# A change to a kernel

A Trainium2 kernel in raw Bass. Each change is traced through the code before it is run; then its result is given, and at the end why.

## The inputs

From the reference program:

~~~python
kernel_name = 'mk_early_fusion_d2_tok_img1024_r4_3ce176'
~~~

The reference program's inputs, by name, type and shape:

~~~text
x: float32 [8, 64, 256, 4]
txt: float32 [8, 32, 256]
L0_tok_Wq_w: float32 [64, 64]
L0_tok_Wq_b: float32 [64]
L0_tok_Wk_w: float32 [64, 64]
L0_tok_Wk_b: float32 [64]
L0_tok_Wv_w: float32 [64, 64]
L0_tok_Wv_b: float32 [64]
L0_tok_w_bias: float32 [256, 256]
L0_tok_out_w: float32 [256, 256]
L0_tok_out_b: float32 [256]
L0_tok_ln_g: float32 [256]
L0_tok_ln_b: float32 [256]
L0_tok_local_mask: bool [256, 256]
L0_attn_W_Q: float32 [512, 256]
L0_attn_W_K: float32 [512, 256]
L0_attn_W_V: float32 [512, 256]
L0_attn_W_g_w: float32 [512, 256]
L0_attn_W_g_b: float32 [512]
L0_attn_W_O: float32 [256, 512]
L0_attn_decay_log: float32 [8]
L0_ffn_weight: float32 [256, 256]
L1_attn_w_qkv: float32 [768, 256]
L1_attn_w_conv1: float32 [256]
L1_ffn_gate_w: float32 [8, 256]
L1_ffn_W1: float32 [8, 384, 256]
L1_ffn_W2: float32 [8, 256, 192]
L1_ffn_Ws1: float32 [768, 256]
L1_ffn_Ws2: float32 [256, 384]
~~~

## The kernel

This version passes the check below. Parts that the changes do not touch are left out, as marked.

~~~python
import itertools
from contextlib import ExitStack
import concourse.bass as bass
from concourse import mybir
F32 = mybir.dt.float32
F32R = mybir.dt.float32r
BF16 = mybir.dt.bfloat16
U8 = mybir.dt.uint8
U32 = mybir.dt.uint32
ALU = mybir.AluOpType
ACT = mybir.ActivationFunctionType
AX = mybir.AxisListType
P = 128
# ... lines 14 to 17 left out
NT = 3
# ... lines 19 to 21 left out
NI = B * T // P
# ... lines 23 to 26 left out
E, HE, HS = 8, 192, 384
# ... lines 28 to 35 left out
DP = 4
DW = T // DP
HB = B // 2
HI = NI // 2
ORDER = [*range(0, 2 * HB), 2 * B, *range(2 * HB, 2 * B), 2 * B + 1]
def ge(eng, sem, value):
    if isinstance(value, int) and value <= 0:
        return
    eng.wait_ge(sem, value)
# ... lines 45 to 69 left out
def token_mixer(nc, g, ins):
    with ExitStack() as ctx:
        def sb(name, shape, dt=F32):
            return ctx.enter_context(nc.sbuf_tensor(name, shape, dt))
        def sem(name):
            return ctx.enter_context(nc.semaphore(name))
        ps = g["ps"]
        hres = g["hres"]
# ... lines 78 to 279 left out
        def _(act):
            act.wait_ge(y_steps, 2)
            nc.scalar.activation(ewt[:], maskf[:], ACT.Exp).then_inc(ew_ready, 1)
            def rates():
                act.wait_ge(gam_in, 16)
                nc.scalar.activation(gam[:], draw[:], ACT.Exp, scale=-1.0).then_inc(gam_steps, 1)
# ... lines 286 to 293 left out
            def exps(b):
# ... lines 295 to 300 left out
                nc.scalar.activation(heads(eq[:, b % 2]), part(0), ACT.Exp, scale=-1.0).then_inc(exps_done, 1)
# ... lines 302 to 410 left out
                nc.gpsimd.tensor_tensor(rstd[:], ve[:], g["mhalf"][:, 0:2].rearrange("p (t a) -> p t a", a=1),
                                        ALU.pow).then_inc(rstd_done, 1)
# ... lines 413 to 464 left out
def norm_stats(nc, step, tiles, stats, mv, ve, tick, var_done, nmu=None):
# ... lines 466 to 474 left out
    nc.vector.tensor_scalar(ve[:, 0:len(tiles)], mv[:, 0:len(tiles), 1:2], LN_EPS, None, ALU.add).then_inc(var_done, 1)
def text_rows(b):
    return slice(TXT * (b % NQ), TXT * (b % NQ) + TXT)
# ... lines 478 to 485 left out
def rows_sums(nc, g, dve, b):
    r = g["rows"]
    step = Steps(dve, r["ln_steps"], 2 * b)
    tiles = [g["hres"][:, 2 * b + t, :] for t in range(2)]
    if starts(b):
        tiles.append(g["hres"][:, text_tile(b), :])
# ... lines 492 to 505 left out
def rows_norm(nc, g, act, b):
# ... lines 507 to 509 left out
    for t in range(NT if starts(b) else 2):
        last = nc.scalar.activation(r["xn"][:, t, :] if t < 2 else r["xn_text"][:],
                                    g["hres"][:, 2 * b + t if t < 2 else text_tile(b), :], ACT.Identity,
                                    bias=r["shift"][:, t, :], scale=r["rstd"][:, t, :])
    last.then_inc(r["xn_done"], 1)
def rows_turn(nc, g, pe, b):
    r, ps, ident = g["rows"], g["ps"], g["ident"]
    xn, xn_text = r["xn"], r["xn_text"]
    pe.wait_ge(r["xn_done"], b + 1)
    if b >= 2:
        pe.wait_ge(r["lo_done"], b)
    q = text_rows(b)
    for fc in range(FC):
        bank = rows_bank(b) + fc
        for t in range(2):
            nc.tensor.transpose(ps[:, bank, t * P:(t + 1) * P], xn[:, t, fc * P:(fc + 1) * P], ident[:])
        if starts(b):
            nc.tensor.transpose(ps[:, bank, T:T + P], xn_text[:, fc * P:(fc + 1) * P], ident[:])
        mm = nc.tensor.transpose(ps[:, bank, L:T], xn_text[q, fc * P:(fc + 1) * P], ident[q, q])
# ... lines 529 to 533 left out
def rows_split(nc, g, dve, b):
    r, n = g["rows"], rows_bank(b)
    dve.wait_ge(r["hi_done"], b + 1)
    nc.vector.tensor_tensor(r["x_lo"][:, b % 2, :, 0:width(b)], g["ps"][:, n:n + 2, 0:width(b)],
                            r["x_hi"][:, b % 2, :, 0:width(b)].bitcast(F32), ALU.subtract).then_inc(r["lo_done"], 1)
# ... lines 539 to 542 left out
def attention_and_ffn(nc, g, ins):
    with ExitStack() as ctx:
        def sb(name, shape, dt=F32):
            return ctx.enter_context(nc.sbuf_tensor(name, shape, dt))
        def sem(name):
            return ctx.enter_context(nc.semaphore(name))
        ps, hres, ident = g["ps"], g["hres"], g["ident"]
        wa_hi, wa_lo = g["wa_hi"], g["wa_lo"]
        x3, mine, agr, ags = g["x3"], g["mine"], g["agr"], g["ags"]
# ... lines 552 to 555 left out
        warm = sb("b_warm", [P, 1])
# ... lines 557 to 577 left out
        spread = sb("b_spread", [P, DP, P])
# ... lines 579 to 599 left out
        junk = g["wo"][:, 0:NT, :]
# ... lines 601 to 619 left out
        lo_done = g["rows"]["lo_done"]
# ... lines 621 to 632 left out
        spread_done = sem("b_spread_done")
# ... lines 634 to 689 left out
        def bank(j):
            return 4 * (j % 2)
        LAST = B - 1
        parts = range(LAST, LAST + NT)
        last_tiles = (2 * LAST, 2 * LAST + 1, text_tile(LAST))
        def unit(u):
            if u >= LAST:
                return [last_tiles[u - LAST]]
            return [2 * u, 2 * u + 1] + ([text_tile(u)] if ends(u) else [])
        def slots(u):
            return slice(u - LAST, u - LAST + 1) if u >= LAST else slice(0, len(unit(u)))
        def columns(u, first):
            n = len(unit(u)) * D
            if u >= LAST:
                return ps[:, first[u - LAST], 0:n]
# ... lines 705 to 712 left out
        def q_turn(u):
            bank = (0, 1, 2)[u - LAST] if u >= LAST else 2
            return ps[:, bank, :].bitcast(BF16)[:, 0:len(unit(u)) * D]
        def out_rows(b, t):
            return ps[:, 3, 0:D] if b == LAST and t else ps[:, 6, t * D:t * D + D]
        def whole_units(u):
            return min(u, LAST)
        def is_batch(b):
            return 0 <= b < B
        def is_unit(u):
            return 0 <= u < LAST
# ... lines 724 to 745 left out
        def _(pe):
# ... lines 747 to 762 left out
            def value_rows(b, tiles):
                cols = slice(2 * DA, 3 * DA)
                for t in tiles:
# ... lines 766 to 771 left out
            def projections(b):
                pe.wait_ge(lo_done, b + 1)
# ... lines 774 to 780 left out
                pe.wait_ge(lo_done, min(b + 2, B))
# ... lines 782 to 805 left out
            def spread_out(b):
                pe.wait_ge(gate_read, 2 * (b + 1))
                pe.wait_ge(rd_done, b + 1)
                for c in range(DP):
                    for j in (0, 2, 3):
                        rows = slice(QR * j, QR * j + QR)
                        mm = nc.tensor.matmul(ps[:, (4, None, 5, 7)[j], c * DW:(c + 1) * DW], spread[rows, c, :],
                                              rd[rows, :], start=True, stop=True)
                        if c == DP - 1 and j:
                            mm.then_inc(spread_done, 1)
                pe.wait_ge(spread_done, 3 * b + 1)
                for c in range(DP):
                    first = T + c % 2 * DW
                    mm = nc.tensor.matmul(ps[:, 4 + c // 2, first:first + DW], spread[QR:2 * QR, c, :], rd[QR:2 * QR, :],
                                          start=True, stop=True)
                mm.then_inc(spread_done, 1)
            def scores(b, j):
# ... lines 823 to 829 left out
                for s in range(NT):
                    m, n = ROWS[s], WIDTHS[s]
                    keys = slice(0, P) if s < 2 else text_rows(b)
                    for r in range(2):
                        rows = slice(DK * r, DK * r + DK)
                        mm = nc.tensor.matmul(ps[keys, bank(j) + r, col:col + n],
# ... lines 836 to 839 left out
            def values(b, j):
# ... lines 841 to 845 left out
                for s in range(NT):
                    n = WIDTHS[s]
                    keys = slice(0, P) if s < 2 else text_rows(b)
# ... lines 849 to 921 left out
            def first_half():
                pe.wait_ge(ag_done, HB)
                pe.wait_ge(masked, NP * B)
                pe.wait_ge(kv_in, 16 * 3)
                yield from agent_products(nc, g, g["e"][0], 0, pe)
            chain = first_half()
            for b in steps:
# ... lines 929 to 942 left out
                if b == LAST:
# ... lines 944 to 954 left out
                    ternary(u)
                    next(chain)
                if is_batch(b):
# ... lines 958 to 965 stand in the diff
                    denominators(b + 1)
                    scores(b + 1, 0)
                    spread_out(b + 1)
                if is_batch(b):
                    output(b, 1)
                    if b == LAST:
# ... lines 972 to 991 left out
            for u in (*range(HB, LAST), *parts):
                late_sums(u)
        @block.scalar
        def _(act):
            def tables():
                act.wait_ge(tables_done, 1)
                nc.scalar.copy(spread[:].rearrange("p c f -> p (c f)"), ps[:, 7, 0:DP * P]).then_inc(tables_done, 1)
            def exps(b, i):
                act.wait_ge(qk_done, NP * b + i + 1)
                ge(act, phi_done, NP * b + i - 1)
                nc.scalar.activation(ex[:, i % 2], ps[:, group(i):group(i) + 2, 0:T], ACT.Exp)
# ... lines 1003 to 1033 left out
            def round_y_text(b):
                nc.scalar.copy(y_hi_text[:, :, text_rows(b)], yt[:, :, L:T]).then_inc(y_hi_done, 1)
            def unit_norm(u):
                act.wait_ge(f_rstd_done, 2 * u + 2)
                for t, i in enumerate(unit(u)):
                    last = nc.scalar.activation(f_xn[:, slots(u)][:, t, :], hres[:, i, :], ACT.Identity,
# ... lines 1040 to 1053 left out
            def agent_norm(u):
                act.wait_ge(rstd3_done, 2 * u + 2)
                for t, i in enumerate(unit(u)):
                    last = nc.scalar.activation(x3[:, i, :], hres[:, i, :], ACT.Identity,
# ... lines 1058 to 1060 left out
            for b in steps:
# ... lines 1062 to 1092 left out
                if b == LAST:
# ... lines 1094 to 1096 left out
                if is_batch(n):
                    gates(n, 0)
                    gates(n, 1)
                    nc.scalar.activation(warm[:], g["gam"][:, 0:1], ACT.Exp)
# ... lines 1101 to 1116 left out
            agent_norm(LAST - 1)
# ... lines 1118 to 1129 left out
        def _(dve):
# ... lines 1131 to 1151 left out
            def split_y(b):
                dve.wait_ge(y_hi_done, (NP + 1) * (b + 1))
                q = text_rows(b)
                nc.vector.tensor_tensor(y_lo_text[:, :, q], yt[:, :, L:T], y_hi_text[:, :, q].bitcast(F32), ALU.subtract)
                nc.vector.tensor_tensor(y_lo[:], yt[:, :, 0:L], y_hi[:].bitcast(F32), ALU.subtract).then_inc(y_lo_done, 1)
            def mask(b, j):
                dve.wait_ge(score_done, NP * b + j + 1)
                ge(dve, num_done, NP * b + j - 1)
                nc.vector.tensor_tensor(a[:, j % 2], ps[:, bank(j):bank(j) + 2, 0:AW],
# ... lines 1161 to 1176 left out
            def invert(b):
                step = Steps(dve, den_steps, b)
                dve.wait_ge(den_done, b + 1)
                ge(dve, spread_done, 3 * b)
                step(nc.vector.tensor_scalar(rd[:], ps[:, 7, 0:DW], ATT_EPS, None, ALU.add))
                nc.vector.reciprocal(rd[:], rd[:]).then_inc(rd_done, 1)
            def divide(b):
                dve.wait_ge(gate_read, 2 * (b + 1))
                dve.wait_ge(spread_done, 3 * b + 2)
                nc.vector.tensor_tensor(sg[:, 3, :], ps[:, 7, 0:T], sg[:, 3, :], ALU.mult).then_inc(sg_done, 1)
                dve.wait_ge(spread_done, 3 * b + 3)
# ... lines 1188 to 1191 left out
            def residual_tile(b, t):
                r = hres[:, 2 * b + t, :]
# ... lines 1194 to 1198 left out
            def residual_text(b):
                dve.wait_ge(wo_done, wo_count(b + 1))
                r = hres[:, text_tile(b), :]
                nc.vector.tensor_tensor(r, ps[:, 2, 0:D], r, ALU.add).then_inc(res_done, 1)
            def ffn_weights():
# ... lines 1204 to 1207 left out
                for q in range(NQ):
                    nc.vector.tensor_copy(g["fold"][text_rows(q), :], ident[text_rows(q), text_rows(q)])
# ... lines 1210 to 1235 left out
            def unit_sums(u):
                step = Steps(dve, f_ln_steps, 2 * u)
                dve.wait_ge(res_done, res_count(u + 1) if u < LAST else res_count(LAST) + 1 + u - LAST)
                ge(dve, f_rstd_done, 2 * whole_units(u))
                norm_stats(nc, step, [hres[:, i, :] for i in unit(u)], f_stats[:, slots(u)], f_mv[:, slots(u)],
# ... lines 1241 to 1259 left out
            def add(u):
                dve.wait_ge(ff_done, u + 1)
                for t, i in enumerate(unit(u)):
                    r = hres[:, i, :]
# ... lines 1264 to 1267 left out
            def agent_norm_sums(u):
# ... lines 1269 to 1271 left out
                norm_stats(nc, step, [hres[:, i, :] for i in unit(u)], stats3[:, slots(u)], mv3[:, slots(u)],
                           ve3[:, slots(u)], tick, var3_done, nmu3[:, slots(u)])
            def agents(u):
                dve.wait_ge(x3_done, u + 1)
                for t, i in enumerate(unit(u)):
                    last = nc.vector.tensor_tensor_reduce(junk[:, slots(u)][:, t, :], x3[:, i, :], ub[:], 1.0, 0.0,
# ... lines 1278 to 1288 left out
            for b in steps:
# ... lines 1290 to 1311 left out
                if b == LAST:
# ... lines 1313 to 1315 left out
                if b == LAST:
# ... lines 1317 to 1321 left out
                if b == LAST:
# ... lines 1323 to 1329 left out
                if b == LAST:
# ... lines 1331 to 1335 left out
                if b == LAST:
# ... lines 1337 to 1343 left out
                if b == LAST:
# ... lines 1345 to 1355 left out
            for t, u in enumerate((one, two)):
                dve.wait_ge(wo_done, wo_count(LAST) + 1 + t)
                residual_tile(LAST, t).then_inc(res_done, 1)
                unit_sums(u)
                next(chain)
            agent_norm_sums(LAST - 1)
            next(chain)
            residual_text(LAST)
# ... lines 1364 to 1369 left out
            agents(LAST - 2)
# ... lines 1371 to 1379 left out
            agents(LAST - 1)
# ... lines 1381 to 1386 left out
        def _(pool):
            def powers(out, in_, s):
                return nc.gpsimd.tensor_tensor(out[:, s], in_[:, s], g["mhalf"][:, s].rearrange(
# ... lines 1390 to 1418 left out
            for b in steps:
                u, n = b - 1, b + 1
                if b == LAST:
# ... lines 1422 to 1444 left out
            agent_root(LAST - 1)
# ... lines 1446 to 1448 left out
def agent_tensors(nc, g, ctx, h):
    def sb(name, shape):
        return ctx.enter_context(nc.sbuf_tensor(f"e{h}_{name}", shape, F32))
    return {
        "junk": sb("junk", [P, 4, D]), "wide": sb("wide", [P, 3, FC, P]), "sel": sb("sel", [P, HB, P]),
        "sel_text": sb("sel_text", [P, P]), "arow": sb("arow", [P, D]), "mx": sb("mx", [P, 2]),
        "ex": sb("ex", [P, D]), "su": sb("su", [P, 2]), "rs": sb("rs", [P, 2]), "diag": sb("diag", [HB, HB]),
        "w8": sb("w8", [P, D]), "score": sb("score", [P, HI]), "score_text": sb("score_text", [P, HB]),
        "pr": sb("pr", [HB, T]), "pr_text": sb("pr_text", [HB, NQ, TXT]), "pxs": sb("pxs", [P, D]),
    }
# ... lines 1459 to 1464 stand in the diff
    return AV * h + n
def act_count(h, n):
    return DIAG * h + n
def half_tiles(h):
    return ORDER[HI * h:HI * h + HI]
def agent_sums(nc, g, h, bank, tiles):
    for i in tiles:
        n = half_tiles(h).index(i)
        mm = nc.tensor.matmul(g["ps"][text_rows(n), bank, 0:D], g["ags"][:, i, :], g["x3"][:, i, :], start=n < NQ,
                              stop=n >= HI - NQ)
    return mm
# ... lines 1476 to 1491 stand in the diff
    ps, ident, fold, kv = g["ps"], g["ident"], g["fold"], g["kv"]
    pe_done, dve_done, act_done, sums_read = g["pe_done"], g["dve_done"], g["act_done"], g["sums_read"]
    acol, attn_t, px = (e["wide"][:, i] for i in range(3))
    if h == 0:
        agent_sums(nc, g, h, 4, half_tiles(h)).then_inc(pe_done, 1)
        yield
    pe.wait_ge(sums_read, 2 * h + 1)
    for c in range(FC):
        mm = nc.tensor.matmul(ps[:, 5, c * B:(c + 1) * B], e["arow"][:, c * P:(c + 1) * P], fold[:, 0:B],
                              start=True, stop=True)
    mm.then_inc(pe_done, 1)
    yield
    pe.wait_ge(sums_read, 2 * h + 2)
    for c in range(FC):
        mm = nc.tensor.matmul(ps[:, 4, 0:D], acol[:, c, :], kv[:, 0, c, :], start=c == 0, stop=c == FC - 1)
    mm.then_inc(pe_done, 1)
    yield
    pe.wait_ge(act_done, act_count(h, EXPED))
    for c in range(FC):
        mm = nc.tensor.transpose(ps[:, 5, c * B:(c + 1) * B], e["ex"][0:B, c * P:(c + 1) * P], ident[0:B, 0:B])
    mm.then_inc(pe_done, 1)
    yield
    pe.wait_ge(dve_done, dve_count(h, ATTN))
    for c in range(FC):
        mm = nc.tensor.matmul(ps[:, 4, 0:D], attn_t[:, c, :], kv[:, 1, c, :], start=c == 0, stop=c == FC - 1)
    mm.then_inc(pe_done, 1)
# ... lines 1518 to 1527 stand in the diff
        nc.tensor.transpose(ps[0:HB, 5, t * P:t * P + P], e["score"][:, t:2 * HB:2], ident[:])
    pe.wait_ge(act_done, act_count(h, TEXT))
    nc.tensor.matmul(ps[0:HB, 5, L:T], e["score_text"][:], fold[:], start=True, stop=True).then_inc(pe_done, 1)
    yield
    pe.wait_ge(act_done, act_count(h, DIAG))
    for t in range(2):
        nc.tensor.matmul(ps[:, 4, t * HB:(t + 1) * HB], e["pr"][:, t * P:t * P + P], e["diag"][:], start=True, stop=True)
    nc.tensor.matmul(ps[:, 4, 2 * HB:3 * HB], e["pr_text"][:].rearrange("b q r -> b (q r)"), e["diag"][:],
                     start=True, stop=True).then_inc(pe_done, 1)
    yield
    pe.wait_ge(dve_done, dve_count(h, PT))
    agent_sums(nc, g, h, 5, half_tiles(h)).then_inc(pe_done, 1)
    yield
    pe.wait_ge(dve_done, dve_count(h, PXS))
    for c in range(FC):
        mm = nc.tensor.matmul(ps[:, 4, c * B:(c + 1) * B], e["pxs"][:, c * P:(c + 1) * P], fold[:, 0:B],
                              start=True, stop=True)
    mm.then_inc(pe_done, 1)
    yield
    pe.wait_ge(dve_done, dve_count(h, PX))
    for c in range(FC):
        mm = nc.tensor.matmul(ps[:, 5, 0:D], px[:, c, :], kv[:, 2, c, :], start=c == 0, stop=c == FC - 1)
    mm.then_inc(pe_done, 1)
    yield
def agent_exps(nc, g, e, h, act):
    ps, act_done, dve_done = g["ps"], g["act_done"], g["dve_done"]
    act.wait_ge(dve_done, dve_count(h, MAXED))
    nc.scalar.activation(e["ex"][:], ps[:, 4, 0:D], ACT.Exp, bias=e["mx"][:, 0:1], accum_out=e["su"][:, 0:1]
                         ).then_inc(act_done, 1)
    nc.scalar.activation(g["tok"][:, h, :], g["tok"][:, h, :], ACT.Exp).then_inc(act_done, 1)
    yield
    own, text = slice(HB * h, HB * h + HB), 2 * B + h
    act.wait_ge(g["scored"], HI * h + HI)
    nc.scalar.activation(e["score_text"][:], g["mine"][:, text, own], ACT.Identity, scale=e["score"][:, 2 * HB:HI]
                         ).then_inc(act_done, 1)
    yield
    act.wait_ge(dve_done, dve_count(h, SCORES_MAXED))
    nc.scalar.activation(e["pr"][:], ps[0:HB, 5, 0:T], ACT.Exp, bias=e["mx"][0:HB, 1:2],
                         accum_out=e["su"][0:HB, 1:2]).then_inc(act_done, 1)
    act.wait_ge(act_done, act_count(h, PR))
    nc.scalar.copy(e["pr_text"][:], e["pr"][:, L:T].rearrange("b (a r) -> b a r", a=1).to_broadcast([HB, NQ, TXT])
                   ).then_inc(act_done, 1)
    yield
    act.wait_ge(dve_done, dve_count(h, SCORES_RS))
    nc.scalar.activation(e["diag"][:], g["ident"][0:HB, 0:HB], ACT.Identity, scale=e["rs"][0:HB, 1:2]
                         ).then_inc(act_done, 1)
    yield
def agent_rows(nc, g, e, h, dve):
    V = nc.vector
    ps, mine, ags, agr, tok = g["ps"], g["mine"], g["ags"], g["agr"], g["tok"]
    pe_done, dve_done, act_done, sums_read = g["pe_done"], g["dve_done"], g["act_done"], g["sums_read"]
    scored, spread_done = g["scored"], g["spread_done"]
    acol, attn_t, px = (e["wide"][:, i] for i in range(3))
    mx, su, rs, score = e["mx"], e["su"], e["rs"], e["score"]
    pairs, own = slice(2 * HB * h, 2 * HB * h + 2 * HB), slice(HB * h, HB * h + HB)
    text = 2 * B + h
    def columns(bank):
# ... lines 1585 to 1594 stand in the diff
                    ).then_inc(dve_done, 1)
    if h == 0:
        dve.wait_ge(pe_done, pe_count(h, SUMMED))
    V.tensor_scalar(e["arow"][:], ps[:, 0 if h else 4, 0:D], float(D) ** -0.5, None, ALU.mult).then_inc(sums_read, 1)
    yield
# ... lines 1600 to 1602 left out
    yield
    dve.wait_ge(pe_done, pe_count(h, SEEN))
    V.tensor_reduce(mx[:, 0:1], ps[:, 4, 0:D], AX.X, ALU.max, negate=True).then_inc(dve_done, 1)
    yield
    dve.wait_ge(act_done, act_count(h, EXPED))
    V.reciprocal(rs[:, 0:1], su[:, 0:1]).then_inc(dve_done, 1)
    dve.wait_ge(pe_done, pe_count(h, EX_TURNED))
    V.tensor_copy(in_strips(attn_t), columns(5)).then_inc(dve_done, 1)
    yield
    dve.wait_ge(pe_done, pe_count(h, WEIGHED))
    dve.wait_ge(dve_done, dve_count(h, RS))
    V.tensor_scalar(e["w8"][:], ps[:, 4, 0:D], rs[:, 0:1], None, ALU.mult).then_inc(dve_done, 1)
    yield
    score_tiles(range(0, 4))
    yield
    score_tiles(range(4, 2 * HB))
    yield
    score_tiles((2 * HB,))
    yield
    dve.wait_ge(pe_done, pe_count(h, SCORES_TURNED))
    V.tensor_reduce(mx[0:HB, 1:2], ps[0:HB, 5, 0:T], AX.X, ALU.max, negate=True).then_inc(dve_done, 1)
    yield
    dve.wait_ge(act_done, act_count(h, PR))
    V.reciprocal(rs[0:HB, 1:2], su[0:HB, 1:2]).then_inc(dve_done, 1)
    yield
    dve.wait_ge(pe_done, pe_count(h, SPLIT))
    V.tensor_tensor(ags[:, pairs, own].rearrange("p (b t) k -> p b t k", t=2),
                    mine[:, pairs, own].rearrange("p (b t) k -> p b t k", t=2),
                    ps[:, 4, 0:2 * HB].rearrange("p (a t k) -> p a t k", a=1, t=2).to_broadcast([P, HB, 2, HB]), ALU.mult)
    V.tensor_tensor(ags[:, text, own], mine[:, text, own], ps[:, 4, 2 * HB:3 * HB], ALU.mult).then_inc(dve_done, 1)
    yield
    dve.wait_ge(act_done, act_count(h, TOK_EXPED))
    rtok = ps[:, 4, L:L + HI]
    V.reciprocal(rtok, tok[:, h, :]).then_inc(dve_done, 1)
    dve.wait_ge(dve_done, dve_count(h, RTOK))
    V.tensor_tensor(tok[:, h, :], rtok, tok[:, h, :], ALU.mult).then_inc(dve_done, 1)
    yield
    dve.wait_ge(pe_done, pe_count(h, PX_SUMMED))
    V.tensor_copy(e["pxs"][:], ps[:, 5, 0:D]).then_inc(dve_done, 1)
    yield
    dve.wait_ge(pe_done, pe_count(h, PX_TURNED))
    V.tensor_copy(in_strips(px), columns(4)).then_inc(dve_done, 1)
    yield
    dve.wait_ge(pe_done, pe_count(h, MIXED))
    V.tensor_copy(g["av"][:], ps[:, 5, 0:D]).then_inc(dve_done, 1)
    yield
def agent_tables(nc, g, e, h):
    fold, sel_ready = g["fold"], g["sel_ready"]
    nc.gpsimd.memset(e["wide"][:], 0.0).then_inc(sel_ready, 1)
    nc.gpsimd.tensor_copy(e["sel"][:], fold[:, HB * h:HB * h + HB].rearrange("p (b a) -> p b a", a=1).to_broadcast(
        [P, HB, P])).then_inc(sel_ready, 1)
# ... lines 1654 to 1664 stand in the diff
def top_two(nc, step, score, bufs):
    n = score.shape[1]
    mx, ex, p, c, one, two, rank = bufs
    def over(t):
# ... lines 1669 to 1671 left out
    yield
# ... lines 1673 to 1684 left out
def mixture(nc, g, ins, out):
    with ExitStack() as ctx:
        def sb(name, shape, dt=F32):
            return ctx.enter_context(nc.sbuf_tensor(name, shape, dt))
        def sem(name):
            return ctx.enter_context(nc.semaphore(name))
        ps, hres, ident = g["ps"], g["hres"], g["ident"]
        dve_done, updated = g["dve_done"], g["updated"]
# ... lines 1693 to 1695 left out
        NC = HS // P
        FIRST = 4
        UNITS = NC * NGR
# ... lines 1699 to 1719 left out
        ve = sb("d_ve", [P, 2, NT, 1])
        rstd = sb("d_rstd", [P, 2, NT, 1])
        nmu = sb("d_nmu", [P, 2, NT, 1])
        shift = sb("d_shift", [P, 2, NT, 1])
# ... lines 1724 to 1729 stand in the diff
        s_si = raw[:, :, SHARED + NT * D:SHARED + NT * D + TP]
        old = g["x3"][:].rearrange("p i f -> p (i f)")
        s_ht_rows = old[:, 0:2 * NC * TP - TP].rearrange("p (n r) -> p n r", r=TP)
        s_ht_last = sb("d_ht_last", [P, TP])
# ... lines 1734 to 1741 left out
        both = sb("r_both", [P, NI, E])
# ... lines 1743 to 1753 left out
        row = sb("r_row", [P, 2, NI])
# ... lines 1755 to 1758 left out
        hot = old[:, 2 * NC * TP:].bitcast(BF16).rearrange("p (n r) -> p n r", n=2 * NI)
# ... lines 1760 to 1771 left out
        tiles = g["kv"][:].rearrange("p a c d -> p (a c) d")
        xg = [tiles[:, u, :] for u in range(NX)]
        yo = [tiles[:, NX, :], tiles[:, NX + 1, :], g["e"][1]["junk"][:, 1, :], g["ub"][:]]
# ... lines 1775 to 1789 left out
        lo_done = sem("d_lo_done")
# ... lines 1791 to 1793 left out
        s_silu_done = sem("d_silu_done")
        s_ht_done = sem("d_ht_done")
# ... lines 1796 to 1803 left out
        idx_done = sem("r_idx_done")
# ... lines 1805 to 1819 left out
        def tile_of(b, t):
            return hres[:, ORDER[NT * b + t], :]
# ... lines 1822 to 1825 left out
        def s_ht(b, i):
            return s_ht_last[:] if b % 2 and i == NC - 1 else s_ht_rows[:, NC * (b % 2) + i, :]
        def pair_of(k):
            return 2 if k < NC * NGR // 2 else 2 + 2 * (k % 2)
        def before(k):
            return k if k < NC * NGR // 2 else k - 1
        block = ctx.enter_context(nc.Block())
        @block.sync
        def _(sp):
# ... lines 1835 to 1850 left out
            for n, i in enumerate(ORDER):
# ... lines 1852 to 1854 left out
                if i < 2 * B:
                    b, t = i // 2, i % 2
                    sp.dma_start(out[b, t * P:(t + 1) * P], hres[:, i, :]).then_inc(out_stored, 16)
                else:
                    for b in range((i - 2 * B) * NQ, (i - 2 * B + 1) * NQ):
                        sp.dma_start(out[b, L:T], hres[text_rows(b), i, :]).then_inc(out_stored, 16)
            sp.wait_ge(out_stored, 16 * (2 * B + B))
        @block.tensor
        def _(pe):
            def turn_x(b):
                pe.wait_ge(xn_done, b + 1)
                ge(pe, lo_done, b)
# ... lines 1867 to 1871 left out
            def gate(b):
                pe.wait_ge(lo_done, b + 1)
# ... lines 1874 to 1878 left out
            def turn_scores(b):
                pe.wait_ge(score_done, 2 * b + 1)
                for t in range(NT):
                    mm = nc.tensor.transpose(ps[:, 7, D + t * E:D + (t + 1) * E], sct[:, t * P:(t + 1) * P],
                                             ident[0:E, 0:E])
# ... lines 1884 to 1892 stand in the diff
                                            w1_lo[:, fc, first:first + P], x_hi(b)[:, fc, :], x_lo(b)[:, fc, :],
                                            fc == 0, fc == FC - 1)
                    mm.then_inc(sh_done, 1)
            def shared_output(b):
                pe.wait_ge(s_ht_done, NC * (b + 1))
                for t in range(NT):
# ... lines 1899 to 1904 left out
                    for i in range(NC):
                        mm = nc.tensor.matmul(ps[:, 6 + t // 2, (t % 2) * D:(t % 2) * D + D],
                                              s_ht(b, i)[:, t * P:t * P + P], ws2[:, i, :],
                                              start=i == 0, stop=i == NC - 1)
                    if t:
                        mm.then_inc(z_done, 1)
            def count():
                pe.wait_ge(both_done, 1)
                pe.wait_ge(lo_done, NGR)
# ... lines 1914 to 1955 left out
            def second(j, e):
                u = j % 2
                pe.wait_ge(ht_done, j + 1)
                ge(pe, yo_done, j - 1)
                for k in range(2):
                    mm = nc.tensor.matmul(ps[:, 6 + u, 0:D], e_ht[:, u, k, :],
# ... lines 1962 to 1994 stand in the diff
            turn_x(4)
            gate(3)
            shared_hidden(4)
# ... lines 1998 to 2006 stand in the diff
            shared_hidden(7)
            count()
            shared_hidden(8)
            shared_output(1)
            shared_hidden(9)
            shared_hidden(10)
            shared_output(2)
            find()
            shared_hidden(11)
            shared_output(3)
            pe.wait_ge(idx_done, 3)
# ... lines 2018 to 2035 left out
            shared_hidden(NC * FIRST)
            pe.wait_ge(yo_done, NB)
            for b in range(FIRST, NGR):
                shared_hidden(NC * b + 1)
                shared_hidden(NC * b + 2)
                if b + 1 < NGR:
                    shared_hidden(NC * b + 3)
                shared_output(b)
        @block.scalar
        def _(act):
# ... lines 2046 to 2059 left out
            def keep_scores(b):
                act.wait_ge(gate_done, 2 * b + 2)
                nc.scalar.copy(score[:, NT * b:NT * b + NT, :],
                               ps[:, 7, D:D + NT * E].rearrange("p (t e) -> p t e", t=NT)).then_inc(score_done, 1)
            def shared_silu(k):
                act.wait_ge(sh_done, 2 * k + 1)
                ge(act, s_ht_done, k - 1)
                nc.scalar.activation(s_si[:, k % 2, :], ps[:, pair_of(k) + 1, 0:TP], ACT.Silu).then_inc(s_silu_done, 1)
# ... lines 2068 to 2076 left out
            def round_w1(n):
                b = ROUND_ORDER[n]
                nc.scalar.copy(part_of(w1_hi, b), part_of(raw, b)).then_inc(w_rounded, 1)
            chain = agent_exps(nc, g, g["e"][1], 1, act)
            act.wait_ge(g["w1_in"], 16 * (E + 1))
            round_w1(0)
            round_w1(1)
            next(chain)
# ... lines 2085 to 2106 stand in the diff
            norm(3)
            round_x(3)
            shared_silu(3)
            norm(4)
            round_x(4)
            gather_scores(3)
            shared_silu(4)
            norm(5)
            round_x(5)
            keep_scores(3)
# ... lines 2117 to 2122 stand in the diff
            nc.scalar.activation(pr[:], ex[:], ACT.Exp).then_inc(score_done, 1)
            for k in range(6, NC * FIRST):
                shared_silu(k)
                if k == 8:
# ... lines 2127 to 2148 left out
            for k in range(NC * FIRST, UNITS):
                shared_silu(k)
        @block.vector
        def _(dve):
            V = nc.vector
            step = Steps(dve, steps, 0)
            def norm_sums(b):
                ln = Steps(dve, ln_steps, b)
                dve.wait_ge(updated, NT * (b + 1))
# ... lines 2158 to 2165 left out
            def split_x(b):
                dve.wait_ge(hi_done, b + 1)
                V.tensor_tensor(x_lo(b), ps[:, 0:2, 0:TP], x_hi(b).bitcast(F32), ALU.subtract
                                ).then_inc(lo_done, 1)
            def gated(k):
                b, i = k // NC, k % NC
                dve.wait_ge(s_silu_done, k + 1)
                dve.wait_ge(sh_done, 2 * k + 2)
                ge(dve, z_done, 2 * (b - 1))
                V.tensor_tensor(s_ht(b, i), ps[:, pair_of(k), 0:TP], s_si[:, k % 2, :], ALU.mult
                                ).then_inc(s_ht_done, 1)
            def take(b):
                for tiles in ((0, 1), (2,)):
                    dve.wait_ge(z_done, 2 * b + 1 + tiles[0] // 2)
                    for t in tiles:
# ... lines 2181 to 2191 left out
            def slots():
# ... lines 2193 to 2201 left out
                yield
# ... lines 2203 to 2207 left out
                yield
# ... lines 2209 to 2212 left out
                step(V.scalar_tensor_tensor(out=row[:], in0=blk[:], scalar=-float(P), in1=sk[:],
# ... lines 2214 to 2219 left out
            def one_hot(part):
                rows = cols[:].rearrange("p (a j) -> p a j", a=1).to_broadcast([P, PART, P])
                n = part * PART
                V.tensor_tensor(hot[:, n:n + PART, :], rows,
                                row[:].rearrange("p k (i a) -> p (k i) a", a=1)[:, n:n + PART].to_broadcast(
                                    [P, PART, P]), ALU.is_equal).then_inc(hot_done, 1)
            def expert_of_block():
# ... lines 2227 to 2230 left out
                V.tensor_copy(bex_i[:], bex[:]).then_inc(idx_done, 1)
            def sources():
                dve.wait_ge(counted, 2)
                V.tensor_copy(parts[:], ps[0:2 * NB, 0, 0:P]).then_inc(hot_done, 1)
                dve.wait_ge(counted, 3)
                found = ps[:, 1, 0:NB]
                step(V.tensor_scalar(late[:], found, NI * P + 0.5, -float(NI * P), ALU.is_gt, ALU.mult))
                step(V.scalar_tensor_tensor(out=src[:], in0=found, scalar=-1.0, in1=late[:], op0=ALU.add, op1=ALU.add))
                step(V.tensor_scalar(src[:], src[:], 0.0, None, ALU.max))
                V.tensor_copy(src_i[:], src[:]).then_inc(idx_done, 1)
                step(V.scalar_tensor_tensor(out=dst[:], in0=found, scalar=0.0, in1=spare[:],
                                            op0=ALU.is_equal, op1=ALU.mult))
                step(V.tensor_tensor(dst[:], found, dst[:], ALU.add))
                V.tensor_copy(dst_i[:], dst[:]).then_inc(idx_done, 1)
# ... lines 2245 to 2249 left out
            def combine(i):
                dve.wait_ge(fetched[i % NG], 16 * (i // NG + 1))
                dve.wait_ge(z_read, 2 * (i // NT) + 2)
                for k in range(2):
                    if k:
                        dve.wait_ge(added, 2 * i + 1)
                    r = hres[:, ORDER[i], :]
                    V.scalar_tensor_tensor(out=r, in0=yg[:, i % NG, k, :], scalar=wk[:, k, i:i + 1],
# ... lines 2258 to 2296 stand in the diff
            split_x(4)
            gated(4)
            split_x(5)
            gated(5)
# ... lines 2301 to 2317 left out
            take(1)
            block_of_row()
            gated(9)
            for part in range(6):
# ... lines 2322 to 2330 stand in the diff
            take(3)
            for j in range(NB):
                u = j % 2
                dve.wait_ge(silu_done, j + 1)
# ... lines 2335 to 2343 left out
            for b in range(FIRST, NGR):
                for k in range(NC):
                    gated(NC * b + k)
# ... lines 2347 to 2354 left out
        def _(pool):
            def root(b):
                mh = g["mhalf"][:, 0:NT].rearrange("p (t a) -> p t a", a=1)
# ... lines 2358 to 2401 left out
            def scatter(j):
                pool.wait_ge(yo_done, j + 1)
                if j == 0:
                    pool.wait_ge(idx_done, 3)
# ... lines 2406 to 2427 left out
            last.then_inc(w_rounded, 1)
            pool.wait_ge(w_rounded, NGR + 1)
            constants()
# ... lines 2431 to 2437 stand in the diff
                if j < NB:
                    gather(j)
                if j >= LAG:
                    scatter(j - LAG)
def late_weights(nc, g, ctx):
    def sb(name, shape, dt=F32):
        return ctx.enter_context(nc.sbuf_tensor(name, shape, dt))
# ... lines 2445 to 2449 left out
def build(nc, ins, out):
    with ExitStack() as ctx:
        def sb(name, shape, dt=F32):
            return ctx.enter_context(nc.sbuf_tensor(name, shape, dt))
        g = {
            "ps": ctx.enter_context(nc.psum_tensor("ps", [P, 8, 512], F32)),
            "hres": sb("hres", [P, NI, D]),
            "ident": sb("ident", [P, P]),
            "mhalf": sb("mhalf", [P, 8]),
            "x3": sb("x3", [P, NI, D]),
# ... lines 2460 to 2464 left out
            "w1_in": ctx.enter_context(nc.semaphore("w1_in")),
# ... lines 2466 to 2470 left out
            "ident_ready": ctx.enter_context(nc.semaphore("ident_ready")),
            "tok": sb("e_tok", [P, 2, HI]),
            **{n: ctx.enter_context(nc.semaphore(f"e_{n}")) for n in (
                "sel_ready", "pe_done", "act_done", "dve_done", "scored", "spread_done", "sums_read", "updated")},
        }
        setup(nc, g)
        with ExitStack() as late:
            late_weights(nc, g, late)
            g["av"] = late.enter_context(nc.sbuf_tensor("e_av", [P, D], F32))
# ... lines 2480 to 2482 left out
        with ExitStack() as attn:
            def sba(name, shape, dt=F32):
                return attn.enter_context(nc.sbuf_tensor(name, shape, dt))
# ... lines 2486 to 2491 left out
            g["rows"] = {
# ... lines 2493 to 2497 left out
                **{n: attn.enter_context(nc.semaphore(f"b_{n}")) for n in (
                    "ln_steps", "var_done", "rstd_done", "xn_done", "x_turned", "hi_done", "lo_done", "txt_in", "mixed")},
# ... lines 2500 to 2502 left out
        with ExitStack() as late:
            late.enter_context(nc.sbuf_tensor("late_weights", [P, 2 * FC * NJ * 2 * HE + FC * E + 2 * E * D + HS // P * D + D],
# ... lines 2505 to 2546 left out
~~~

## The check

Each version is built for the chip and then run in the instruction-level simulator with its race detector on. The run must end, and the outputs must be finite and agree with the reference within bounds. A version can fail by a data race, a semaphore race, a deadlock, NaN or inf, wrong values, a read of memory that it has not written, or a refusal by the build. The simulator fills memory that was never written with NaN and refuses most reads of bytes that still belong to an earlier tile.

## Change 1, to the kernel above

~~~diff
--- before.py
+++ after.py
@@ -958,8 +958,6 @@
                     if is_batch(b + 1):
                         pe.wait_ge(gate_read, 2 * (b + 1) + 1)
                     output(b, 0)
-                if b == LAST:
-                    next(chain)
                 if b == -1:
                     ffn_weights()
                 if is_batch(b + 1):
@@ -1459,6 +1457,8 @@
 SUMMED, AROW_TURNED, SEEN, EX_TURNED, WEIGHED, SCORES_TURNED, SPLIT, PX_SUMMED, PX_TURNED, MIXED = range(1, 11)
 ZEROED, MAXED, RS, ATTN, W8, SCORES_MAXED, SCORES_RS, PT, RTOK, TOK, PXS, PX, AV = range(1, 14)
 EXPED, TOK_EXPED, TEXT, PR, PR_TEXT, DIAG = range(1, 7)
+SCORE_BANKS = ((0, 1, 4, 5), (6, 7, 4, 5))
+ADD_BANKS = ((2, 3, 6, 7), (0, 1, 4, 5))
 def pe_count(h, n):
     return (MIXED - 1) * h + n
 def dve_count(h, n):
@@ -1476,16 +1476,13 @@
 def in_strips(t):
     return t.rearrange("p c (q r) -> p c q r", q=NQ)[:, :, :, 0:B]
 def spread_of(g, banks, n):
-    bank, half = (banks[n // 4], n // 2 % 2) if n < 2 * HB else (banks[2], 0)
+    bank, half = (banks[n // 2], 0) if n < 2 * HB else (banks[HB - 1], 1)
     return g["ps"][:, bank, half * D:half * D + D]
-def spread_batches(nc, g, e, h, row, banks):
+def spread(nc, g, e, h, row, banks):
     for k in range(HB):
-        strip = text_rows(k // 2)
+        strip = text_rows(k)
         mm = nc.tensor.matmul(spread_of(g, banks, 2 * k), e["sel"][strip, k, :], row[strip, :], start=True, stop=True)
-        if k % 2:
-            mm.then_inc(g["spread_done"], 1)
-def spread_text(nc, g, e, h, row, banks):
-    strip = text_rows(h)
+    mm.then_inc(g["spread_done"], 1)
     nc.tensor.matmul(spread_of(g, banks, 2 * HB), e["sel_text"][strip, :], row[strip, :], start=True, stop=True
                      ).then_inc(g["spread_done"], 1)
 def agent_products(nc, g, e, h, pe):
@@ -1518,10 +1515,7 @@
     yield
     pe.wait_ge(dve_done, dve_count(h, W8))
     pe.wait_ge(g["sel_ready"], 3 * h + 3)
-    spread_batches(nc, g, e, h, e["w8"], (4, 5))
-    yield
-    pe.wait_ge(g["scored"], HI * h + 4)
-    spread_text(nc, g, e, h, e["w8"], (4, 5, 4))
+    spread(nc, g, e, h, e["w8"], SCORE_BANKS[h])
     yield
     pe.wait_ge(g["scored"], HI * h + HI)
     for t in range(2):
@@ -1585,10 +1579,10 @@
         return ps[:, bank, 0:FC * B].rearrange("p (c a b) -> p c a b", c=FC, a=1).to_broadcast([P, FC, NQ, B])
     def score_tiles(tiles):
         for n in tiles:
-            dve.wait_ge(spread_done, 6 * h + 1 + n // 4)
+            dve.wait_ge(spread_done, 4 * h + 1 + n // (2 * HB))
             if n >= 4 or h:
                 dve.wait_ge(scored, HI * h + n - 3)
-            V.tensor_tensor_reduce(e["junk"][:, n % 4, :], g["x3"][:, half_tiles(h)[n], :], spread_of(g, (4, 5, 4), n),
+            V.tensor_tensor_reduce(e["junk"][:, n % 4, :], g["x3"][:, half_tiles(h)[n], :], spread_of(g, SCORE_BANKS[h], n),
                                    1.0, 0.0, ALU.mult, ALU.add, score[:, n:n + 1]).then_inc(scored, 1)
     V.tensor_tensor(tok[:, h, 0:2 * HB], agr[:, pairs], agr[:, pairs], ALU.subtract)
     V.tensor_tensor(tok[:, h, 2 * HB:HI], agr[:, text:text + 1], agr[:, text:text + 1], ALU.subtract
@@ -1654,11 +1648,11 @@
     nc.gpsimd.tensor_copy(e["sel_text"][:].rearrange("p (q r) -> p q r", q=HB),
                           fold[:, HB * h:HB * h + HB].rearrange("p (b a) -> p b a", a=1).to_broadcast([P, HB, TXT])
                           ).then_inc(sel_ready, 1)
-def add_agents(nc, g, h, dve, banks, tiles):
+def add_agents(nc, g, h, dve, tiles):
     for n in tiles:
         i = half_tiles(h)[n]
-        dve.wait_ge(g["spread_done"], 6 * h + 4 + n // 4)
-        nc.vector.scalar_tensor_tensor(out=g["hres"][:, i, :], in0=spread_of(g, banks, n),
+        dve.wait_ge(g["spread_done"], 4 * h + 3 + n // (2 * HB))
+        nc.vector.scalar_tensor_tensor(out=g["hres"][:, i, :], in0=spread_of(g, ADD_BANKS[h], n),
                                        scalar=g["tok"][:, h, n:n + 1], in1=g["hres"][:, i, :],
                                        op0=ALU.mult, op1=ALU.add).then_inc(g["updated"], 1)
 NB = 2 * B * T // P + E * (P - 1) // P
@@ -1724,6 +1718,7 @@
         eps = sb("d_eps", [P, NT, 1])
         minus = sb("d_minus", [P, NT, 1])
         tick = sb("d_tick", [P, 1])
+        warm = sb("d_warm", [P, 1])
         xn = raw[:, :, SHARED:SHARED + NT * D].rearrange("p u (t f) -> p u t f", t=NT)
         g_hi = sb("d_g_hi", [P, FC, E], F32R)
         g_lo = sb("d_g_lo", [P, FC, E], F32R)
@@ -1884,9 +1879,14 @@
                 mm.then_inc(gate_done, 1)
             def shared_hidden(k):
                 b, i = k // NC, k % NC
-                pe.wait_ge(lo_done, b + 1)
                 for half in (1, 0):
-                    ge(pe, s_silu_done if half else s_ht_done, before(k))
+                    hidden_half(k, half)
+            def hidden_half(k, half):
+                b, i = k // NC, k % NC
+                if half:
+                    pe.wait_ge(lo_done, b + 1)
+                ge(pe, s_silu_done if half else s_ht_done, before(k))
+                if True:
                     first = E * 2 * HE + half * HS + i * P
                     for fc in range(FC):
                         mm = split_products(nc, ps[:, pair_of(k) + half, 0:TP], w1_hi[:, fc, first:first + P],
@@ -1962,33 +1962,31 @@
                                           w2[:, k, bass.ds(e, 1), :].rearrange("p a f -> p (a f)"),
                                           start=k == 0, stop=k == 1)
                 mm.then_inc(y_done, 1)
-            spread_batches(nc, g, g["e"][0], 0, g["av"], (2, 3, 6))
-            spread_text(nc, g, g["e"][0], 0, g["av"], (2, 3, 6))
+            spread(nc, g, g["e"][0], 0, g["av"], ADD_BANKS[0])
             chain = agent_products(nc, g, g["e"][1], 1, pe)
             for _ in range(5):
                 next(chain)
             turn_x(0)
-            next(chain)
             turn_x(1)
             pe.wait_ge(const, 2)
             gate(0)
             next(chain)
-            shared_hidden(0)
+            hidden_half(0, 1)
             turn_scores(0)
             next(chain)
+            hidden_half(0, 0)
+            next(chain)
             gate(1)
             next(chain)
-            next(chain)
             turn_x(2)
+            next(chain)
             turn_scores(1)
-            next(chain)
+            pe.wait_ge(lo_done, NT)
+            pe.wait_ge(dve_done, dve_count(1, AV))
+            spread(nc, g, g["e"][1], 1, g["av"], ADD_BANKS[1])
             gate(2)
-            pe.wait_ge(dve_done, dve_count(1, AV))
-            spread_batches(nc, g, g["e"][1], 1, g["av"], (4, 5, 4))
             shared_hidden(1)
             turn_scores(2)
-            pe.wait_ge(updated, HI + 4)
-            spread_text(nc, g, g["e"][1], 1, g["av"], (4, 5, 4))
             shared_hidden(2)
             turn_x(3)
             shared_hidden(3)
@@ -1998,9 +1996,10 @@
             turn_x(5)
             turn_scores(3)
             gate(4)
-            shared_hidden(5)
+            hidden_half(5, 1)
             turn_scores(4)
             gate(5)
+            hidden_half(5, 0)
             turn_scores(5)
             shared_output(0)
             shared_hidden(6)
@@ -2085,22 +2084,22 @@
             round_w1(2)
             round_w1(3)
             norm(0)
+            round_w1(4)
             round_x(0)
             norm(1)
-            round_w1(4)
+            round_w1(5)
             next(chain)
             round_x(1)
             gather_scores(0)
             next(chain)
+            keep_scores(0)
             next(chain)
             norm(2)
             shared_silu(0)
-            keep_scores(0)
             gather_scores(1)
             round_x(2)
             keep_scores(1)
             gather_scores(2)
-            round_w1(5)
             shared_silu(1)
             keep_scores(2)
             shared_silu(2)
@@ -2117,6 +2116,7 @@
             gather_scores(4)
             shared_silu(5)
             keep_scores(4)
+            nc.scalar.activation(warm[:], g["mhalf"][:, 0:1], ACT.Exp)
             gather_scores(5)
             keep_scores(5)
             act.wait_ge(steps, 2)
@@ -2258,39 +2258,38 @@
                                            in1=r, op0=ALU.mult, op1=ALU.add
                                            ).then_inc(added, 1)
             chain = agent_rows(nc, g, g["e"][1], 1, dve)
-            first_banks, next_banks = (2, 3, 6), (4, 5, 4)
-            next(chain)
-            add_agents(nc, g, 0, dve, first_banks, range(0, 3))
-            next(chain)
-            add_agents(nc, g, 0, dve, first_banks, range(3, 5))
+            next(chain)
+            add_agents(nc, g, 0, dve, range(0, 3))
+            next(chain)
+            add_agents(nc, g, 0, dve, range(3, 5))
             next(chain)
             norm_sums(0)
             next(chain)
-            add_agents(nc, g, 0, dve, first_banks, range(5, HI))
+            add_agents(nc, g, 0, dve, range(5, HI))
             next(chain)
             norm_sums(1)
             next(chain)
             next(chain)
+            next(chain)
             split_x(0)
-            next(chain)
             norm_sums(2)
-            next(chain)
             split_x(1)
             next(chain)
+            next(chain)
+            next(chain)
             gated(0)
             next(chain)
             next(chain)
             next(chain)
             split_x(2)
             next(chain)
-            next(chain)
-            add_agents(nc, g, 1, dve, next_banks, range(0, 4))
+            add_agents(nc, g, 1, dve, range(0, 4))
             norm_sums(3)
             gated(1)
-            add_agents(nc, g, 1, dve, next_banks, range(4, 6))
+            add_agents(nc, g, 1, dve, range(4, 6))
             norm_sums(4)
             gated(2)
-            add_agents(nc, g, 1, dve, next_banks, range(6, HI))
+            add_agents(nc, g, 1, dve, range(6, HI))
             norm_sums(5)
             split_x(3)
             gated(3)
@@ -2322,9 +2321,9 @@
                 one_hot(part)
                 if part == 2:
                     gated(10)
+            sources()
             expert_of_block()
             take(2)
-            sources()
             gated(11)
             split_rows(0)
             split_rows(1)
@@ -2431,7 +2430,7 @@
             for b in range(3, NGR):
                 root(b)
             tile_part()
-            pool.wait_ge(idx_done, 2)
+            pool.wait_ge(idx_done, 1)
             for u in range(2):
                 pool.wait_ge(x_stored[u], 16 * NGR // 2)
             for j in range(NB + LAG):
~~~

### Trace

1. The diff in order.
- PE attention loop: one `next(chain)` at `b == LAST` is removed.
- `SCORE_BANKS` and `ADD_BANKS` are added. `spread_of` now places two tiles per bank, with text in half 1 of the fourth bank.
- `spread` replaces `spread_batches` and `spread_text`: strips 0 to 3, two `spread_done` increments per call.
- `agent_products` loses one yield and its `scored` wait.
- `score_tiles` and `add_agents` get new `spread_done` thresholds and banks.
- `d_warm` is added, with an Exp on ScalarE.
- `shared_hidden` is split into `hidden_half`.
- The PE, ACT and DVE orders in `mixture` change.
- `sources()` moves before `expert_of_block()`, and the Pool wait on `idx_done` drops from 2 to 1.

2. Sizes: `HB` is 4 from the four-bank tuples, so `HI` is 9, NT 3, NGR 6 and NC 3. Two halves of `D` fill a 512-column bank, so D is 256.

3. Do the new strips hold the right rows? `sel` and `sel_text` are broadcasts of `fold` columns, and `ffn_weights` copies the same identity block into all four strips of `fold`. `in_strips(attn_t)` and `in_strips(px)` are written for every q, and `w8` and `av` cover 128 partitions. Strips 2 and 3 therefore hold the same rows as 0 and 1. After the loop `strip` is `text_rows(3)`, which is equally valid.

4. Do row tiles collide on the PE? k = 0..3 use four strips and four different banks. Text shares both strip 3 and bank `banks[3]` with k = 3. It is the same row tile, so queue order serves. The text's `start=True` clears bits but not data, as the Trainium skill's PSUM page states.

5. Do the counts agree? A call gives +1 after the batches and +1 after text, so 4 per half. Scores wait for `4 * h + 1 + n // 8`: 1 for n = 0..7 and 2 for n = 8 in half 0; 5 and 6 in half 1. Adds wait for 3 and 4, then 7 and 8. The byte data are present at each read.

6. Yields in half 1. PE has AROW_TURNED, SEEN, EX_TURNED, WEIGHED, spread, SCORES_TURNED, SPLIT, PX_SUMMED, PX_TURNED and MIXED: 10, against 5 + 5 calls. DVE has 15 yields and 5 + 3 + 3 + 3 + 1 calls. ACT keeps four. All counts match.

7. Is there a cycle in the new order?
- PE `turn_x(1)` needs `lo_done` 1 from `split_x(0)`, now after the three score steps, which need only the fifth PE step.
- ACT TEXT needs `scored` 18 and then `round_x(1)`. PE `gate(0)` then reaches SCORES_TURNED.
- DVE `split_x(1)` needs `round_x(1)`, which precedes PR on ACT.
- `keep_scores(0)` needs `turn_scores(0)`, which follows only `hidden_half(0, 1)`. DIAG then releases SPLIT.
- `gated(0)` needs `hidden_half(0, 0)`, issued before PX_SUMMED.
- `split_x(2)` needs `gather_scores(1)` and `turn_x(2)`, both before MIXED on their queues.
No cycle appears in the printed lines.

8. Does half 1's score spread overwrite add data in banks 6 and 7? `ADD_BANKS[0]` puts n = 4..8 there. DVE runs `add_agents(..., range(5, HI))` before its fifth `next`, which issues W8, and PE waits for W8. DVE is a strict FIFO by the TensorE page, so the reads precede. Banks 2 and 3 are read before `split_x(0)`, which `hidden_half(0, 1)` awaits through `lo_done`.

9. `ADD_BANKS[1]` uses 0, 1, 4, 5. PE waits `lo_done` 3 and AV, covering the x reads and chain reads. `turn_x(3)` comes after `shared_hidden(2)`, whose half 0 needs `gated(1)`, itself after adds n = 0..3. Closed.

10. `hidden_half(5, 1)`, `gate(5)`, `hidden_half(5, 0)`: `silu(5)` needs `sh_done` 11 from the first half. `split_x(5)` follows `gated(4)`, and `gated(5)` awaits count 12. No hang.

11. `idx_done`: `src_i` now gives 1, `dst_i` 2, `bex_i` 3. The gather waits 1; PE and scatter wait 3. `sources` needs `find()`, which follows `shared_output(2)`, after `take(1)` rather than `take(2)`. The inner lines of `find` and `expert_of_block` are left out. The warm Exp reads `mhalf`, already used earlier by Pool.

12. Bank ordering between PE and DVE inside one spread. In half 1, k = 3 writes bank 5 columns 0..255 and raises `spread_done` to 5. The next PE instruction writes bank 5 columns 256..511 on all partitions and raises it to 6. DVE tiles n = 6 and 7 read bank 5 columns 0..255 and wait only for `4 + 1 + 6 // 8` = 5 and for `scored` 12 and 13. Does anything put the text matmul before those reads? The two score `next(chain)` calls for tiles 0 to 7 stand together, with no PE wait between them; value 6 is first awaited at n = 8. The removed text step has no replacement wait. Nothing orders this write and these reads.

13. Is that only disjoint bytes? The PSUM page says a PE write and a VectorE read in one bank and quadrant collide even at disjoint columns, and asks for guarding by bank. The removed wait `HI * h + 4` covered all four readers of bank 4, though the overwritten half had only two. In time, six reduces stand before n = 6, so an actual overlap is unlikely; an ordering-based detector still sees the pair.

14. Do the adds share the gap? For half 0, n = 6 follows DVE waits on later `pe_done` values, so text is complete. For half 1, `gated(1)` waits on later PE work. Both close.

15. Half 0's scores use banks 0 and 1 in the last attention step. The surrounding PE lines are left out, so their reuse is not judged.

16. Weighing: values, counts and queue order hold. The one open access is the text write in `banks[3]` against tiles 6 and 7, unordered at bank level on every schedule. A bank conflict report is the likeliest failure; a detector that looks only at bytes or actual overlap would let it pass.

Verdict before the run: it fails with a data race (chance of passing: 45 in 100).

### Result

The version failed with a data race.

~~~text
PsumBankConflict: PSUM bank conflict (core 0): DVE READ(ps) and the earlier PE WRITE(ps) both use PSUM bank 5, partitions 0-31, and nothing orders them: the earlier instruction is PE instruction #1962 and engine DVE is only synchronized with PE instructions through #1961.
Prior Instruction I-2900 :  PE Matmult out=[dt.float32@ps_set+2816:[[4096, 128], [1, 256]]] in=[dt.float32@e0_w8_set+24576:[[256, 32], [1, 256]], dt.float32@e0_sel_text_set+12288:[[128, 32], [1, 128]]] start_tensor_calc=True stop_tensor_calc=True tile_size=(32, 128) tile_position=(96, 0)  update:S[e_spread_done]++1
Current Instruction I-4421 : DVE TENSOR_TENSOR_REDUCE wait:S[e_scored]>=3 out=[dt.float32@e0_junk_set+512:[[1024, 128], [1, 256]], dt.float32@e0_score_set+6:[[9, 128], [1, 1]]] in=[dt.float32@x3_set+1536:[[4608, 128], [1, 256]], dt.float32@ps_set+2560:[[4096, 128], [1, 256]], 0, 1] isa_opcode=174 verify=True op_name=TENSOR_TENSOR_REDUCE rd1_en=True subdim=0 shape=CustomDveShape.TTSS imm2=0.0 row=1 perf_max=0 stateful=False 
~~~

## Trying a fix

Step 12 found the fault for half 1. The message gives its half 0 twin: `e0_sel_text` writes bank 5 at 2816, raising `spread_done` to 2, while the tile at 2560 (n = 6, `e_scored` 3) awaited only 1. Tiles 6 and 7 must await the text increment.

~~~diff
--- before.py
+++ after.py
@@ -1580,5 +1580,5 @@
     def score_tiles(tiles):
         for n in tiles:
-            dve.wait_ge(spread_done, 4 * h + 1 + n // (2 * HB))
+            dve.wait_ge(spread_done, 4 * h + 1 + n // (2 * HB - 2))
             if n >= 4 or h:
                 dve.wait_ge(scored, HI * h + n - 3)
@@ -1652,5 +1652,5 @@
     for n in tiles:
         i = half_tiles(h)[n]
-        dve.wait_ge(g["spread_done"], 4 * h + 3 + n // (2 * HB))
+        dve.wait_ge(g["spread_done"], 4 * h + 3 + n // (2 * HB - 2))
         nc.vector.scalar_tensor_tensor(out=g["hres"][:, i, :], in0=spread_of(g, ADD_BANKS[h], n),
                                        scalar=g["tok"][:, h, n:n + 1], in1=g["hres"][:, i, :],
~~~

With `HB` 4 the divisor is 6, so tiles 6, 7 and 8 await the second increment of their spread, in the scores and the adds alike. The text matmul follows the batches with no new PE wait, so no cycle arises and no count changes. The remaining risk is a conflict hidden by this one, likely in the left-out attention lines around banks 0 and 1. Chance of passing: 73 in 100.

The patched version passed the check.

The run confirms that waiting for the text increment closes the conflict; the patched version was not run on a chip. The patch cures the fault and gives up only the overlap of tiles 6 and 7 with the text matmul. "must await the text increment" is too strong: issuing text before the k = 3 matmul, with the increment that tiles 6 and 7 await still raised by the k = 3 matmul, would also order it. The `add_agents` hunk was not tested alone, and step 14 finds those reads already ordered.

## Why change 1 failed

The rule is in the message and in the Trainium skill's PSUM page: a TensorE write and a VectorE read in one bank and quadrant collide even at disjoint columns. Before the change, score text had its own step behind `pe.wait_ge(g["scored"], HI * h + 4)`, after every reader of the bank it took. A real overlap would harm a chip, by that page; the reduces in between make it unlikely, but nothing forbids it; not run.

The trace in hindsight. The forecast before the first run was right. Steps 12 and 13 decided it, and they hold: the early wait of tiles 6 and 7, the text write behind it, and the bank-level rule. Step 12 traced half 1, while the message shows the same gap first in half 0. The result settles step 16's doubt: the checker does compare whole banks by ordering. Step 11 touched left-out lines of `find` and `expert_of_block`, and step 15 left half 0's bank reuse unjudged; the patched version passed with both unchanged.

To carry over. When a matmul is packed into a PSUM bank behind the increment that releases that bank's readers, check every reader of that bank in the quadrants written, not only of the columns written: either the reader waits for a count raised after that matmul, or the matmul waits for a count raised after the reader.
